# A change to a kernel

A Trainium2 kernel in Tile for eight cores. Each change is traced through the code before it is run; then its result is given, and at the end why.

## The inputs

From the reference program:

~~~python
kernel_name = 'mk_xattn_ffn_d2_seqx_r8_54e696'
~~~

The reference program's inputs, by name, type and shape, before any split over the cores:

~~~text
x: bfloat16 [32, 128, 128]
ctx_1024: bfloat16 [32, 128, 128]
L0_xattn_w_q: bfloat16 [128, 128]
L0_xattn_b_q: bfloat16 [128]
L0_xattn_w_k: bfloat16 [128, 128]
L0_xattn_b_k: bfloat16 [128]
L0_xattn_w_v: bfloat16 [128, 128]
L0_xattn_b_v: bfloat16 [128]
L0_xattn_w_o: bfloat16 [128, 128]
L0_xattn_b_o: bfloat16 [128]
L0_ffn_gate_w: bfloat16 [8, 128]
L0_ffn_expert_w: bfloat16 [8, 128, 128]
L1_xattn_Wq: bfloat16 [128, 128]
L1_xattn_bq: bfloat16 [128]
L1_xattn_Wk: bfloat16 [128, 128]
L1_xattn_bk: bfloat16 [128]
L1_xattn_Wv: bfloat16 [128, 128]
L1_xattn_bv: bfloat16 [128]
L1_xattn_Wo: bfloat16 [128, 128]
L1_xattn_bo: bfloat16 [128]
L1_ffn_router_w: bfloat16 [128, 8]
L1_ffn_gate_proj: bfloat16 [8, 128, 352]
L1_ffn_up_proj: bfloat16 [8, 128, 352]
L1_ffn_down_proj: bfloat16 [8, 352, 128]
~~~

## The kernel

This version passes the check below.

~~~python
import heapq
import numpy as np
import concourse.bass as bass
import concourse.tile as tile
from concourse import mybir
from concourse.replica_groups import PhysicalAddress, get_dma_mask_from_physical, logical_to_physical_core_id
BF = mybir.dt.bfloat16
FH = mybir.dt.float16
F32 = mybir.dt.float32
U32 = mybir.dt.uint32
ACTF = mybir.ActivationFunctionType
ALU = mybir.AluOpType
PSUM = bass.MemoryType.PSUM
NB = 4
P = 128
H = 16
DH = 8
E = 8
F = 352
SCALE = float(1.0 / np.sqrt(8.0))
def input_shard_spec():
    ax = ("core_a", "core_b", "hbm")
    return {"x": (ax, None, None), "ctx_1024": (ax, None, None)}
def kernel(tc, ins, outs):
    nc = tc.nc
    out = outs[0]
    x_d, ctx_d = ins["x"], ins["ctx_1024"]
    hm = ((np.arange(P)[:, None] // DH) % 4 == np.arange(4)[None, :]).astype(np.float32)
    cst_d = nc.inline_tensor(np.concatenate([hm, np.tile(np.arange(8, dtype=np.float32), (P, 1))], axis=1), "c_f32")
    with (
        tc.tile_pool(name="const", bufs=1) as cp,
        tc.tile_pool(name="work", bufs=4) as wp,
        tc.tile_pool(name="ps", bufs=8, space=PSUM) as ps,
    ):
        def gen(shape, dt=F32):
            return ps.tile(shape, dt, name="g", tag="g")
        def wk(shape, dt, name, bufs=None):
            if bufs is None:
                return wp.tile(shape, dt, name=name, tag=name)
            return wp.tile(shape, dt, name=name, tag=name, bufs=bufs)
        cx = cp.tile([P, NB, P], BF, name="cx")
        nc.scalar.dma_start(out=cx[:], in_=ctx_d.rearrange("b t d -> t b d"))
        xb = cp.tile([P, NB, P], BF, name="xb")
        nc.sync.dma_start(out=xb[:], in_=x_d.rearrange("b t d -> t b d"))
        w0 = cp.tile([P, 4, P], BF, name="w0")
        names0 = ["L0_xattn_w_q", "L0_xattn_w_k", "L0_xattn_w_v", "L0_xattn_w_o"]
        nc.scalar.dma_start(out=w0[:, 1, :], in_=ins[names0[1]][:, :])
        cst = cp.tile([P, 12], F32, name="cst")
        nc.sync.dma_start(out=cst[:], in_=cst_d[:])
        hmask = cst[:, 0:4]
        iota8 = cst[:, 4:12]
        nc.sync.dma_start(out=w0[:, 0, :], in_=ins[names0[0]][:, :])
        nc.sync.dma_start(out=w0[:, 2, :], in_=ins[names0[2]][:, :])
        nc.sync.dma_start(out=w0[:, 3, :], in_=ins[names0[3]][:, :])
        bo = cp.tile([P, 2, P], BF, name="bo")
        nc.sync.dma_start(out=bo[:, 0, :], in_=ins["L0_xattn_b_o"][:].partition_broadcast(P))
        gw = cp.tile([E, P], BF, name="gw")
        nc.sync.dma_start(out=gw[:], in_=ins["L0_ffn_gate_w"][:, :])
        ew = cp.tile([P, E, P], BF, name="ew")
        nc.sync.dma_start(out=ew[:], in_=ins["L0_ffn_expert_w"].rearrange("e f h -> f e h"))
        w1 = cp.tile([P, 4, P], BF, name="w1")
        for i, n in enumerate(["L1_xattn_Wq", "L1_xattn_Wk", "L1_xattn_Wv", "L1_xattn_Wo"]):
            nc.sync.dma_start(out=w1[:, i, :], in_=ins[n][:, :])
        nc.sync.dma_start(out=bo[:, 1, :], in_=ins["L1_xattn_bo"][:].partition_broadcast(P))
        rw = cp.tile([P, E], BF, name="rw")
        nc.sync.dma_start(out=rw[:], in_=ins["L1_ffn_router_w"][:, :])
        wg = cp.tile([P, E * F + 32], BF, name="wg")
        wu = cp.tile([P, E * F + 32], BF, name="wu")
        nc.sync.dma_start(out=wg[:, :E * F].rearrange("d (e f) -> d e f", e=E),
                          in_=ins["L1_ffn_gate_proj"].rearrange("e d f -> d e f"))
        nc.sync.dma_start(out=wu[:, :E * F].rearrange("d (e f) -> d e f", e=E),
                          in_=ins["L1_ffn_up_proj"].rearrange("e d f -> d e f"))
        wd = cp.tile([P, E, 3, P], BF, name="wd")
        dn = ins["L1_ffn_down_proj"]
        nc.sync.dma_start(out=wd[:, :, 0, :], in_=dn[:, 0:128, :].rearrange("e f d -> f e d"))
        nc.sync.dma_start(out=wd[:, :, 1, :], in_=dn[:, 128:256, :].rearrange("e f d -> f e d"))
        nc.sync.dma_start(out=wd[:96, :, 2, :], in_=dn[:, 256:352, :].rearrange("e f d -> f e d"))
        if True:
            zero = cp.tile([P, 512], BF, name="zero")
            idb = cp.tile([P, P], BF, name="idb")
            idh = cp.tile([P, P], FH, name="idh")
            mhalf = cp.tile([P, NB], F32, name="mhalf")
            pb = cp.tile([P, 4], BF, name="pb")
            pbf = cp.tile([P, 4], F32, name="pbf")
            nc.vector.memset(zero[:], 0.0)
            nc.vector.memset(idb[:], 1.0)
            nc.vector.memset(mhalf[:], -0.5)
            nc.gpsimd.affine_select(out=idb[:], in_=idb[:], pattern=[[-1, P]], compare_op=ALU.is_equal, fill=0.0,
                                    base=0, channel_multiplier=1)
            for i, n in enumerate(["L0_xattn_b_q", "L0_xattn_b_v", "L1_xattn_bq", "L1_xattn_bv"]):
                nc.gpsimd.dma_start(out=pb[:, i:i + 1], in_=ins[n][:].unsqueeze(1))
            nc.vector.tensor_copy(idh[:], idb[:])
            warm = gen([P, 512])
            for _ in range(7):
                nc.tensor.matmul(warm[:], lhsT=zero[:, 0:P], rhs=zero[:], start=True, stop=True)
            cxT = cp.tile([P, NB, P], BF, name="cxT")
            w0T = cp.tile([P, 4, P], BF, name="w0T")
            W = [[w0T[:, i, :] for i in range(4)], [w1[:, i, :] for i in range(4)]]
            xn0 = cp.tile([P, NB, P], FH, name="xn0")
            xnT = cp.tile([P, NB, P], FH, name="xnT")
            mv0 = cp.tile([P, NB, 2], F32, name="mv0")
            rs0 = cp.tile([P, NB], F32, name="rs0")
            KT, V = [None] * 2, [None] * 2
            KT[0] = cp.tile([P, 4, NB * P], FH, name="ktm0")
            KT[1] = cp.tile([P, 4, NB * P], FH, name="ktm1")
            V[0] = cp.tile([P, NB, H, DH + 1], FH, name="v0")
            V[1] = cp.tile([P, NB, H, DH + 1], FH, name="v1")
            def stats0(b):
                st = wk([P, 6], F32, "st")
                nc.vector.bn_stats(out=st[:], in_=xb[:, b, :])
                nc.vector.bn_aggr(out=mv0[:, b, :], in_=st[:])
            def rstd0(b0, b1):
                nc.vector.tensor_scalar(rs0[:, b0:b1], mv0[:, b0:b1, 1], 1e-5, None, ALU.add)
                nc.gpsimd.tensor_tensor(rs0[:, b0:b1], rs0[:, b0:b1], mhalf[:, b0:b1], ALU.pow)
            def norm0(b):
                nc.vector.tensor_scalar(xn0[:, b, :], xb[:, b, :], mv0[:, b, 0:1], rs0[:, b:b + 1], ALU.subtract, ALU.mult)
            def transposed(src_aps, ident, dt):
                tp = gen([P, len(src_aps), P], dt)
                for i, s in enumerate(src_aps):
                    nc.tensor.transpose(tp[:, i, :], s, ident)
                return tp
            stats0(0)
            rstd0(0, 1)
            t_cx = transposed([cx[:, b, :] for b in range(NB)], idb[:], BF)
            nc.scalar.copy(cxT[:], t_cx[:])
            t_wk = transposed([w0[:, 1, :]], idb[:], BF)
            nc.vector.tensor_copy(w0T[:, 1:2, :], t_wk[:])
            t_wq = transposed([w0[:, 0, :]], idb[:], BF)
            nc.vector.tensor_copy(w0T[:, 0:1, :], t_wq[:])
            g_k = gen([P, NB * P])
            nc.tensor.matmul(g_k[:], lhsT=W[0][1], rhs=cxT[:].rearrange("p b t -> p (b t)"), start=True, stop=True)
            norm0(0)
            t_x0 = transposed([xn0[:, 0, :]], idh[:], FH)
            def keys0(lo, hi):
                for j in range(2):
                    nc.scalar.mul(KT[0][:, j, lo:hi], g_k[:, lo:hi], hmask[:, j:j + 1])
                for j in range(2, 4):
                    nc.vector.tensor_scalar(KT[0][:, j, lo:hi], g_k[:, lo:hi], hmask[:, j:j + 1], None, ALU.mult)
            keys0(0, P)
            nc.vector.tensor_copy(xnT[:, 0:1, :], t_x0[:])
            nc.gpsimd.tensor_copy(pbf[:, 0:2], pb[:, 0:2])
            for b in range(1, NB):
                stats0(b)
            rstd0(1, 4)
            t_wv = transposed([w0[:, 2, :]], idb[:], BF)
            nc.scalar.copy(w0T[:, 2:3, :], t_wv[:])
            t_wo = transposed([w0[:, 3, :]], idb[:], BF)
            keys0(P, NB * P)
            rall = cp.tile([P, 2, NB, H], F32, name="rall")
            ones = cp.tile([P, 1], F32, name="ones")
            nc.vector.memset(ones[:], 1.0)
            state = {"exp": 0, "router": 0}
            def need(*keys):
                while not all(state.get(k) for k in keys):
                    yield None, 0.05
            def setup1():
                nc.gpsimd.memset(V[0][:, :, :, DH:DH + 1], 1.0)
                g = gen([P, NB, H, DH])
                for b in range(NB):
                    nc.tensor.matmul(g[:, b, :, :].rearrange("p h d -> p (h d)"), lhsT=cxT[:, b, :], rhs=W[0][2],
                                     start=True, stop=True)
                yield "P", 0.4
                nc.vector.tensor_copy(V[0][:, :, :, 0:DH], g[:])
                state["v0"] = 1
                yield "V", 0.6
                for b in range(1, NB):
                    norm0(b)
                    yield "V", 0.22, "run"
                t_x = transposed([xn0[:, b, :] for b in range(1, NB)], idh[:], FH)
                yield "P", 0.2
                nc.vector.tensor_copy(xnT[:, 1:NB, :], t_x[:])
                state["xnT"] = 1
                yield "V", 0.3
                nc.scalar.copy(w0T[:, 3:4, :], t_wo[:])
                state["wo"] = 1
                yield "A", 0.2
            ewT = cp.tile([P, E, P], BF, name="ewT")
            gwT = cp.tile([P, E], BF, name="gwT")
            cmask = cp.tile([P, P], BF, name="cmask")
            def setup2():
                yield None, 2.0
                tp = gen([P, E], BF)
                nc.tensor.transpose(tp[:], gw[:], idb[:E, :E])
                nc.vector.tensor_copy(gwT[:], tp[:])
                state["gw"] = 1
                nc.gpsimd.memset(cmask[:], 0.0)
                nc.gpsimd.affine_select(out=cmask[:], in_=cmask[:], pattern=[[1, P]], compare_op=ALU.is_ge, fill=-1e30,
                                        base=0, channel_multiplier=-1)
                nc.gpsimd.tensor_copy(pbf[:, 2:4], pb[:, 2:4])
                nc.gpsimd.memset(every[:], 0.0)
                state["cc"] = comm.__enter__()
                nc.gpsimd.memset(wg[:, E * F:], 0.0)
                nc.gpsimd.memset(wu[:, E * F:], 0.0)
                yield "G", 4.0, "bg"
                for k in range(2):
                    tp = gen([P, 4, P], BF)
                    for i in range(4):
                        nc.tensor.transpose(tp[:, i, :], ew[:, 4 * k + i, :], idb[:])
                    yield "P", 0.45
                    nc.vector.tensor_copy(ewT[:, 4 * k:4 * k + 4, :], tp[:])
                    state["ew%d" % k] = 1
                    yield "V", 0.33
                kt = cp.tile([P, NB * P], FH, name="kt1")
                g = gen([P, NB * P])
                nc.tensor.matmul(g[:], lhsT=W[1][1], rhs=cxT[:].rearrange("p b t -> p (b t)"), start=True, stop=True)
                yield "P", 0.43
                nc.scalar.copy(kt[:], g[:])
                yield "A", 0.48
                for j in range(4):
                    nc.vector.tensor_scalar(KT[1][:, j, :], kt[:], hmask[:, j:j + 1], None, ALU.mult)
                    yield "V", 0.26
                nc.gpsimd.memset(V[1][:, :, :, DH:DH + 1], 1.0)
                g = gen([P, NB, H, DH])
                for b in range(NB):
                    nc.tensor.matmul(g[:, b, :, :].rearrange("p h d -> p (h d)"), lhsT=cxT[:, b, :], rhs=W[1][2],
                                     start=True, stop=True)
                yield "P", 0.43
                nc.scalar.copy(V[1][:, :, :, 0:DH], g[:])
                state["kv1"] = 1
                yield "A", 0.48
            def layernorm(src, dst):
                st = wk([P, 6], F32, "st")
                nc.vector.bn_stats(out=st[:], in_=src)
                mv = wk([P, 2], F32, "mv")
                yield "V", 0.2
                nc.vector.bn_aggr(out=mv[:], in_=st[:])
                yield "V", 0.08
                rs = wk([P, 1], F32, "rs")
                nc.gpsimd.tensor_scalar(rs[:], mv[:, 1:2], 1e-5, None, ALU.add)
                nc.gpsimd.tensor_tensor(rs[:], rs[:], mhalf[:, 0:1], ALU.pow)
                yield "G", 0.78
                nc.vector.tensor_scalar(dst, src, mv[:, 0:1], rs[:], ALU.subtract, ALU.mult)
                yield "V", 0.3
            def attention(l, b, xT, exact):
                q = gen([P, P])
                nc.tensor.matmul(q[:], lhsT=W[l][0], rhs=xT, start=True, stop=True)
                yield "P", 0.06
                qT = wk([P, P], FH, "qT")
                if l == 0:
                    nc.vector.tensor_scalar(qT[:], q[:], pbf[:, 2 * l:2 * l + 1], None, ALU.add)
                    yield "V", 0.26
                else:
                    nc.scalar.activation(qT[:], q[:], ACTF.Identity, bias=pbf[:, 2 * l:2 * l + 1])
                    yield "A", 0.25
                pr = wk([P, H, P], BF, "pr")
                if exact:
                    px = wk([P, H, P], FH, "px", 1)
                    sx = wk([P, 4, P], F32, "sx", 1)
                    mx = wk([P, H], F32, "mx", 1)
                    for g4 in range(4):
                        r = slice(32 * g4, 32 * g4 + 32)
                        s = gen([P, 4, P])
                        if l == 1:
                            nc.tensor.matmul(s[:], lhsT=cmask[:], rhs=idb[:].unsqueeze(1).broadcast_to([P, 4, P]),
                                             start=True, stop=False, skip_group_check=True)
                        nc.tensor.matmul(s[:], lhsT=qT[r, :], rhs=KT[l][r, :, b * P:(b + 1) * P],
                                         start=(l == 0), stop=True, skip_group_check=True)
                        m4 = mx[:, 4 * g4:4 * g4 + 4]
                        nc.vector.tensor_reduce(out=m4, in_=s[:], axis=mybir.AxisListType.X, op=ALU.max)
                        nc.vector.tensor_tensor(sx[:], s[:], m4.unsqueeze(2).broadcast_to([P, 4, P]), ALU.subtract)
                        nc.scalar.activation(px[:, 4 * g4:4 * g4 + 4, :], sx[:], ACTF.Exp, scale=SCALE)
                        tp = gen([P, 4, P], FH)
                        for j in range(4):
                            nc.tensor.transpose(tp[:, j, :], px[:, 4 * g4 + j, :], idh[:])
                        nc.vector.tensor_copy(pr[:, 4 * g4:4 * g4 + 4, :], tp[:])
                else:
                    ss = []
                    for g4 in range(4):
                        s = gen([P, 4, P])
                        if l == 1 and g4 >= 2:
                            nc.tensor.matmul(s[:], lhsT=idb[:], rhs=cmask[:].unsqueeze(1).broadcast_to([P, 4, P]),
                                             start=True, stop=False, skip_group_check=True)
                        ss.append(s)
                    for j in range(4):
                        for g4 in range(4):
                            r = slice(32 * g4, 32 * g4 + 32)
                            nc.tensor.matmul(ss[g4][:, j, :], lhsT=KT[l][r, j, b * P:(b + 1) * P], rhs=qT[r, :],
                                             start=(l == 0 or g4 < 2), stop=True, skip_group_check=True)
                    yield "P", 0.35 + 0.5 * l
                    for g4 in range(4):
                        ph = pr[:, 4 * g4:4 * g4 + 4, :]
                        nc.scalar.activation(ph, ss[g4][:], ACTF.Exp, scale=0.5 * SCALE)
                        yield ("A", 0.48, "run") if g4 < 3 else ("A", 0.48)
                        if l == 1 and g4 < 2:
                            nc.gpsimd.affine_select(out=ph, in_=ph, pattern=[[0, 4], [1, P]], compare_op=ALU.is_ge, fill=0.0,
                                                    base=0, channel_multiplier=-1)
                            yield "G", 0.58, "bg"
                yield from need("kv1" if l else "v0")
                o = gen([P, H, DH + 1])
                for h in range(H):
                    nc.tensor.matmul(o[:, h, :], lhsT=pr[:, h, :], rhs=V[l][:, b, h, :], start=True, stop=True)
                yield "P", 0.45
                rc = rall[:, l, b, :]
                nc.vector.reciprocal(rc, o[:, :, DH])
                on = wk([P, H, DH], FH, "on")
                if l == 1:
                    state["att"] += 1
                nc.vector.tensor_tensor(on[:], o[:, :, 0:DH], rc.unsqueeze(2).broadcast_to([P, H, DH]), ALU.mult)
                yield "V", 0.5
                tp = gen([P, P], FH)
                nc.tensor.transpose(tp[:], on[:].rearrange("p h d -> p (h d)"), idh[:])
                y = gen([P, P])
                nc.tensor.matmul(y[:], lhsT=idb[:], rhs=bo[:, l, :], start=True, stop=False)
                if l == 0:
                    nc.tensor.matmul(y[:], lhsT=idb[:], rhs=xb[:, b, :], start=False, stop=False)
                yield "P", 0.18
                oT = wk([P, P], FH, "oT")
                if l == 0:
                    nc.vector.tensor_scalar(oT[:], tp[:], pbf[:, 2 * l + 1:2 * l + 2], None, ALU.add)
                    yield "V", 0.2
                else:
                    nc.scalar.activation(oT[:], tp[:], ACTF.Identity, bias=pbf[:, 2 * l + 1:2 * l + 2])
                    yield "A", 0.25
                yield from need("wo")
                nc.tensor.matmul(y[:], lhsT=oT[:], rhs=W[l][3], start=False, stop=True)
                yield "P", 0.06
                return y
            def transpose1(src, dst):
                tp = gen([P, P], FH)
                nc.tensor.transpose(tp[:], src, idh[:])
                yield "P", 0.06
                nc.scalar.copy(dst, tp[:])
                yield "A", 0.16
            def diagonals(w8):
                dg = wk([P, E, P], FH, "dg")
                for k in range(2):
                    nc.gpsimd.affine_select(out=dg[:, 4 * k:4 * k + 4, :], in_=w8[:, 4 * k:4 * k + 4].unsqueeze(2).broadcast_to([P, 4, P]),
                                            pattern=[[0, 4], [-1, P]], compare_op=ALU.is_equal, fill=0.0, base=0, channel_multiplier=1)
                    yield ("G", 0.58, "run") if k == 0 else ("G", 0.58)
                return dg
            x3 = cp.tile([P, NB, P], F32, name="x3")
            flag = cp.tile([1, 1], mybir.dt.int32, name="flag")
            state["att"] = 0
            x3nT = cp.tile([P, NB, P], FH, name="x3nT")
            xw = [cp.tile([P, E, 2, P], FH, name="xw%d" % i) for i in range(2)]
            fin = cp.tile([P, NB, P], BF, name="fin")
            def batch(b, exact=False):
                if b:
                    yield from need("xnT")
                y = yield from attention(0, b, xnT[:, b, :], exact)
                x1 = wk([P, P], F32, "x1")
                nc.scalar.copy(x1[:], y[:])
                yield "A", 0.16, "bg"
                xn = wk([P, P], FH, "xn")
                yield from layernorm(y[:], xn[:])
                xT = wk([P, P], FH, "xT")
                yield from transpose1(xn[:], xT[:])
                yield from need("gw", "ew0", "ew1")
                gs = gen([P, E])
                nc.tensor.matmul(gs[:], lhsT=xT[:], rhs=gwT[:], start=True, stop=True)
                yield "P", 0.05
                m8 = wk([P, 8], F32, "m8")
                nc.vector.max(out=m8[:], in_=gs[:])
                yield "V", 0.08
                i8 = wk([P, 8], U32, "i8")
                nc.vector.max_index(out=i8[:], in_max=m8[:], in_values=gs[:])
                ys = wk([P, E, P], FH, "xe")
                yv = []
                for k in range(2):
                    g = gen([P, 4, P])
                    nc.tensor.matmul(g[:].rearrange("p e t -> p (e t)"), lhsT=xT[:],
                                     rhs=ewT[:, 4 * k:4 * k + 4, :].rearrange("p e t -> p (e t)"), start=True, stop=True)
                    yv.append(g)
                yield "P", 0.43, "bg"
                yield "V", 0.08
                oh = wk([P, E], FH, "oh")
                nc.vector.tensor_tensor(oh[:], iota8, i8[:, 0:1].broadcast_to([P, E]), ALU.is_equal)
                yield "V", 0.08
                nc.scalar.copy(ys[:, 0:4, :], yv[0][:])
                yield "A", 0.48, "bg"
                nc.vector.tensor_copy(ys[:, 4:8, :], yv[1][:])
                yield "V", 0.6, "bg"
                dg = yield from diagonals(oh[:])
                y = gen([P, P])
                nc.tensor.matmul(y[:], lhsT=idh[:], rhs=xn[:], start=True, stop=False)
                for e in range(E):
                    nc.tensor.matmul(y[:], lhsT=dg[:, e, :], rhs=ys[:, e, :], start=False, stop=(e == E - 1))
                yield "P", 0.5
                x2 = wk([P, P], F32, "x2")
                nc.vector.tensor_tensor(x2[:], y[:], x1[:], ALU.add)
                yield "V", 0.2
                xn = wk([P, P], FH, "xn")
                yield from layernorm(x2[:], xn[:])
                xT = wk([P, P], FH, "xT")
                yield from transpose1(xn[:], xT[:])
                yield from need("kv1")
                y = yield from attention(1, b, xT[:], exact)
                nc.vector.tensor_tensor(x3[:, b, :], y[:], x2[:], ALU.add)
                yield "V", 0.2
                state["exp"] += 1
                xn = wk([P, P], FH, "xn")
                yield from layernorm(x3[:, b, :], xn[:])
                yield from transpose1(xn[:], x3nT[:, b, :])
                rs = gen([P, E])
                nc.tensor.matmul(rs[:], lhsT=x3nT[:, b, :], rhs=rw[:], start=True, stop=True)
                yield "P", 0.05
                m8 = wk([P, 8], F32, "m8")
                nc.vector.max(out=m8[:], in_=rs[:])
                yield "V", 0.08
                i8 = wk([P, 8], U32, "i8")
                nc.vector.max_index(out=i8[:], in_max=m8[:], in_values=rs[:])
                df = wk([P, 2], F32, "df")
                nc.vector.tensor_tensor(df[:, 0:1], m8[:, 0:1], m8[:, 1:2], ALU.subtract)
                yield "V", 0.2
                nc.scalar.activation(df[:, 1:2], df[:, 0:1], ACTF.Tanh, scale=0.5)
                yield "A", 0.1, "bg"
                oh2 = wk([P, 2, E], F32, "oh2")
                nc.vector.tensor_tensor(oh2[:], iota8.unsqueeze(1).broadcast_to([P, 2, E]),
                                        i8[:, 0:2].unsqueeze(2).broadcast_to([P, 2, E]), ALU.is_equal)
                hd = wk([P, 2, E], F32, "hd")
                nc.gpsimd.tensor_tensor(hd[:, 0, :], oh2[:, 0, :], oh2[:, 1, :], ALU.subtract)
                nc.gpsimd.tensor_tensor(hd[:, 1, :], oh2[:, 0, :], oh2[:, 1, :], ALU.add)
                yield "V", 0.1
                yield "G", 0.35
                w8f = wk([P, E], F32, "w8f")
                nc.vector.scalar_tensor_tensor(w8f[:], hd[:, 0, :], df[:, 1:2], hd[:, 1, :], ALU.mult, ALU.add)
                w8 = wk([P, E], FH, "w8")
                nc.vector.tensor_scalar(w8[:], w8f[:], 0.5, None, ALU.mult)
                yield "V", 0.3
                dg = yield from diagonals(w8[:])
                for k in range(2):
                    g = gen([P, 4, P])
                    nc.tensor.matmul(g[:].rearrange("p e t -> p (e t)"), lhsT=xn[:],
                                     rhs=dg[:, 4 * k:4 * k + 4, :].rearrange("p e t -> p (e t)"), start=True, stop=True)
                    yield "P", 0.22
                    dst = xw[b // 2][:, 4 * k:4 * k + 4, b % 2, :]
                    if k == 0:
                        nc.scalar.copy(dst, g[:])
                        yield "A", 0.48, "bg"
                    else:
                        nc.vector.tensor_copy(dst, g[:])
                        yield "V", 0.6
                state["router"] += 1
            def guard():
                while state["att"] < NB:
                    yield None, 0.3
                ra = rall[:].rearrange("p l b h -> p (l b h)")
                bad = cp.tile([P, P], F32, name="bad")
                bc = cp.tile([P, 1], F32, name="bc")
                nc.vector.tensor_scalar(bad[:], ra, 1e12, None, ALU.is_lt)
                nc.vector.scalar_tensor_tensor(bad[:], ra, 1e-20, bad[:], ALU.is_gt, ALU.mult, accum_out=bc[:])
                yield "V", 0.6
                g = gen([1, 1])
                nc.tensor.matmul(g[:], lhsT=bc[:], rhs=ones[:], start=True, stop=True)
                yield "P", 0.1
                nc.vector.tensor_copy(flag[:], g[:])
                yield "V", 0.1
                state["flagged"] = 1
                state["flag"] = nc.values_load(flag[0:1, 0:1], engines=[mybir.EngineType.PE, mybir.EngineType.Activation, mybir.EngineType.DVE, mybir.EngineType.Pool], min_val=0, max_val=P * P)
            def moe(hf):
                while state["exp"] < NB or state["router"] < 2 * hf + 2 or (hf and not state.get("half")):
                    yield None, 0.3
                yield from experts(hf)
                if hf == 0:
                    yield from need("flagged")
                    with tc.If(state["flag"] < P * P + 1):
                        for b in range(NB):
                            for _ in batch(b, True):
                                pass
                        for _ in experts(0):
                            pass
                    state["half"] = 1
                send(hf)
            def experts(hf):
                xT = x3nT[:, 2 * hf:2 * hf + 2, :].rearrange("p b t -> p (b t)")
                pend = None
                y = None
                def down(u, hh):
                    for k in range(2):
                        e, i = divmod(2 * u + k, 3)
                        kk = 96 if i == 2 else 128
                        for t in range(2):
                            nc.tensor.matmul(y[:, t, :], lhsT=hh[:kk, k, 128 * t:128 * t + 128], rhs=wd[:kk, e, i, :],
                                             start=(u == 0 and k == 0 and t == 0), stop=(u == 11 and k == 1), skip_group_check=True)
                for u in range(12):
                    gp = gen([P, 2, 256])
                    for k in range(2):
                        e, i = divmod(2 * u + k, 3)
                        c = e * F + 128 * i
                        nc.tensor.matmul(gp[:, k, :], lhsT=wg[:, c:c + 128], rhs=xT, start=True, stop=True)
                    sg = wk([P, 2, 256], FH, "sg", 3)
                    nc.scalar.activation(sg[:], gp[:], ACTF.Silu)
                    up = gen([P, 2, 256])
                    for k in range(2):
                        e, i = divmod(2 * u + k, 3)
                        c = e * F + 128 * i
                        nc.tensor.matmul(up[:, k, :], lhsT=wu[:, c:c + 128],
                                         rhs=xw[hf][:, e, :, :].rearrange("p b t -> p (b t)"), start=True, stop=True)
                    yield "P", 0.55
                    hh = wk([P, 2, 256], FH, "hh", 4)
                    nc.vector.tensor_tensor(hh[:], up[:], sg[:], ALU.mult)
                    if pend is not None:
                        if y is None:
                            y = gen([P, 2, P])
                        down(*pend)
                        yield "P", 0.3
                    pend = (u, hh)
                down(*pend)
                nc.vector.tensor_tensor(fin[:, 2 * hf:2 * hf + 2, :], y[:], x3[:, 2 * hf:2 * hf + 2, :], ALU.add)
                yield "V", 0.4
            every = cp.tile([P, 2, 8, 2 * P], BF, name="every")
            def route(arm, src, dst):
                first = arm.logical - arm.logical % 8
                ps, pd = (logical_to_physical_core_id(first + r, arm.node_id_4, trn_type="TRN2") for r in (src, dst))
                return PhysicalAddress.from_phys(pd, node_id=arm.node_id_4), get_dma_mask_from_physical(ps, pd)
            def send(hf):
                for arm in tc.SwitchCoreId([mybir.EngineType.Pool]):
                    rank = arm.logical % 8
                    to, engines = route(arm, rank, 0)
                    state["cc"].remote_dma(every[:, hf, rank, :], fin[:, 2 * hf:2 * hf + 2, :].rearrange("p b d -> p (b d)"),
                                  remote_sem=state["cc"].sems[hf], pid=to.pnc, routing_id=to.rid, dma_engine_mask=engines)
                    if rank == 0:
                        n = sum(route(arm, r, 0)[1].bit_count() for r in range(8))
                        state["cc"].wait_inc(state["cc"].sems[hf], n, acquire=[every[:, hf]])
                eng = (nc.sync, nc.sync if hf == 0 else nc.scalar)
                for k in range(2):
                    eng[k].dma_start(out=out.rearrange("(r b) t d -> b t r d", r=8)[2 * hf + k],
                                     in_=every[:, hf, :, P * k:P * k + P])
            comm = tc.collective(replica_groups=[list(range(8))], shared_outs=[every[:]], sems=2)
            with tc.manual_schedule(engines={mybir.EngineType.PE, mybir.EngineType.Activation, mybir.EngineType.DVE, mybir.EngineType.Pool}):
                free = {"P": 0.0, "A": 0.0, "V": 0.0, "G": 0.0, None: 0.0}
                heap = [(0.0, 8, setup1()), (0.0, 9, setup2())] + [(2.0 * b, b, batch(b)) for b in range(NB)]
                heap += [(1.0, 9.5, guard()), (1.0, 10, moe(0)), (1.0, 11, moe(1))]
                heapq.heapify(heap)
                while heap:
                    t, k, gen_ = heapq.heappop(heap)
                    while state["exp"] < NB and free["P"] + 0.8 < t:
                        nc.tensor.matmul(warm[:], lhsT=zero[:, 0:P], rhs=zero[:], start=True, stop=True)
                        free["P"] += 0.5
                    try:
                        e, dt, *kind = next(gen_)
                    except StopIteration:
                        continue
                    done = (t if e is None else max(t, free[e])) + dt
                    free[e] = done
                    heapq.heappush(heap, (t if kind == ["bg"] else done if kind == ["run"] else done + 0.18, k, gen_))
        comm.__exit__(None, None, None)
~~~

## The check

Each version is built for the chip and then run in the instruction-level simulator with its race detector on. The run must end, and the outputs must be finite and agree with the reference within bounds. A version can fail by a data race, a semaphore race, a deadlock, NaN or inf, wrong values, a read of memory that it has not written, or a refusal by the build. The simulator fills memory that was never written with NaN and refuses most reads of bytes that still belong to an earlier tile. Tile gives a tile its slot at its first write; tiles of one tag take their slots in the order in which the code first writes them, while other ready work may be reordered; a deadlock over slots is found when the kernel is built. The race detector takes semaphore waits and drains, with what follows from them, as order. Queue order serves between TensorE's matmuls and transposes, except in the row-tile case below; on another engine it does not order a compute instruction's write after an earlier compute instruction's read, whatever the distance. It also counts as data races, when nothing orders them, two engines on one PSUM bank and 32-partition quadrant, reads included; two matmuls from different row tiles of one tiling mode into one bank and quadrant; and two Pool instructions in which different Q7 cores both read or both write the same 16 partitions, the cores being counted from each operand's start partition. A wait on an engine's compute instruction covers its earlier compute instructions. Most reads of SBUF or PSUM bytes last written under another tensor's name are refused, padding included.

## Change 1, to the kernel above

~~~diff
--- before.py
+++ after.py
@@ -1,4 +1,5 @@
 import heapq
+from types import SimpleNamespace
 import numpy as np
 import concourse.bass as bass
 import concourse.tile as tile
@@ -231,7 +232,7 @@
                 yield "G", 0.78
                 nc.vector.tensor_scalar(dst, src, mv[:, 0:1], rs[:], ALU.subtract, ALU.mult)
                 yield "V", 0.3
-            def attention(l, b, xT, exact):
+            def attention(l, B, xT, exact):
                 q = gen([P, P])
                 nc.tensor.matmul(q[:], lhsT=W[l][0], rhs=xT, start=True, stop=True)
                 yield "P", 0.06
@@ -253,7 +254,7 @@
                         if l == 1:
                             nc.tensor.matmul(s[:], lhsT=cmask[:], rhs=idb[:].unsqueeze(1).broadcast_to([P, 4, P]),
                                              start=True, stop=False, skip_group_check=True)
-                        nc.tensor.matmul(s[:], lhsT=qT[r, :], rhs=KT[l][r, :, b * P:(b + 1) * P],
+                        nc.tensor.matmul(s[:], lhsT=qT[r, :], rhs=B.K[l][r, :, :],
                                          start=(l == 0), stop=True, skip_group_check=True)
                         m4 = mx[:, 4 * g4:4 * g4 + 4]
                         nc.vector.tensor_reduce(out=m4, in_=s[:], axis=mybir.AxisListType.X, op=ALU.max)
@@ -274,7 +275,7 @@
                     for j in range(4):
                         for g4 in range(4):
                             r = slice(32 * g4, 32 * g4 + 32)
-                            nc.tensor.matmul(ss[g4][:, j, :], lhsT=KT[l][r, j, b * P:(b + 1) * P], rhs=qT[r, :],
+                            nc.tensor.matmul(ss[g4][:, j, :], lhsT=B.K[l][r, j, :], rhs=qT[r, :],
                                              start=(l == 0 or g4 < 2), stop=True, skip_group_check=True)
                     yield "P", 0.35 + 0.5 * l
                     for g4 in range(4):
@@ -288,9 +289,9 @@
                 yield from need("kv1" if l else "v0")
                 o = gen([P, H, DH + 1])
                 for h in range(H):
-                    nc.tensor.matmul(o[:, h, :], lhsT=pr[:, h, :], rhs=V[l][:, b, h, :], start=True, stop=True)
+                    nc.tensor.matmul(o[:, h, :], lhsT=pr[:, h, :], rhs=B.V[l][:, h, :], start=True, stop=True)
                 yield "P", 0.45
-                rc = rall[:, l, b, :]
+                rc = B.rc[l]
                 nc.vector.reciprocal(rc, o[:, :, DH])
                 on = wk([P, H, DH], FH, "on")
                 if l == 1:
@@ -302,7 +303,7 @@
                 y = gen([P, P])
                 nc.tensor.matmul(y[:], lhsT=idb[:], rhs=bo[:, l, :], start=True, stop=False)
                 if l == 0:
-                    nc.tensor.matmul(y[:], lhsT=idb[:], rhs=xb[:, b, :], start=False, stop=False)
+                    nc.tensor.matmul(y[:], lhsT=idb[:], rhs=B.xb, start=False, stop=False)
                 yield "P", 0.18
                 oT = wk([P, P], FH, "oT")
                 if l == 0:
@@ -332,12 +333,19 @@
             flag = cp.tile([1, 1], mybir.dt.int32, name="flag")
             state["att"] = 0
             x3nT = cp.tile([P, NB, P], FH, name="x3nT")
-            xw = [cp.tile([P, E, 2, P], FH, name="xw%d" % i) for i in range(2)]
+            xw = cp.tile([P, E, NB, P], FH, name="xw")
             fin = cp.tile([P, NB, P], BF, name="fin")
-            def batch(b, exact=False):
+            def operands(b):
+                c = slice(b * P, b * P + P)
+                return SimpleNamespace(xnT=xnT[:, b, :], xb=xb[:, b, :], K=[k[:, :, c] for k in KT], V=[v[:, b] for v in V],
+                                       rc=[rall[:, l, b, :] for l in range(2)],
+                                       x3=x3[:, b, :], x3nT=x3nT[:, b, :], xw=xw[:, :, b, :])
+            def batch(b, B=None):
+                exact = B is not None
                 if b:
                     yield from need("xnT")
-                y = yield from attention(0, b, xnT[:, b, :], exact)
+                B = B or operands(b)
+                y = yield from attention(0, B, B.xnT, exact)
                 x1 = wk([P, P], F32, "x1")
                 nc.scalar.copy(x1[:], y[:])
                 yield "A", 0.16, "bg"
@@ -384,15 +392,15 @@
                 xT = wk([P, P], FH, "xT")
                 yield from transpose1(xn[:], xT[:])
                 yield from need("kv1")
-                y = yield from attention(1, b, xT[:], exact)
-                nc.vector.tensor_tensor(x3[:, b, :], y[:], x2[:], ALU.add)
+                y = yield from attention(1, B, xT[:], exact)
+                nc.vector.tensor_tensor(B.x3, y[:], x2[:], ALU.add)
                 yield "V", 0.2
                 state["exp"] += 1
                 xn = wk([P, P], FH, "xn")
-                yield from layernorm(x3[:, b, :], xn[:])
-                yield from transpose1(xn[:], x3nT[:, b, :])
+                yield from layernorm(B.x3, xn[:])
+                yield from transpose1(xn[:], B.x3nT)
                 rs = gen([P, E])
-                nc.tensor.matmul(rs[:], lhsT=x3nT[:, b, :], rhs=rw[:], start=True, stop=True)
+                nc.tensor.matmul(rs[:], lhsT=B.x3nT, rhs=rw[:], start=True, stop=True)
                 yield "P", 0.05
                 m8 = wk([P, 8], F32, "m8")
                 nc.vector.max(out=m8[:], in_=rs[:])
@@ -423,7 +431,7 @@
                     nc.tensor.matmul(g[:].rearrange("p e t -> p (e t)"), lhsT=xn[:],
                                      rhs=dg[:, 4 * k:4 * k + 4, :].rearrange("p e t -> p (e t)"), start=True, stop=True)
                     yield "P", 0.22
-                    dst = xw[b // 2][:, 4 * k:4 * k + 4, b % 2, :]
+                    dst = B.xw[:, 4 * k:4 * k + 4, :]
                     if k == 0:
                         nc.scalar.copy(dst, g[:])
                         yield "A", 0.48, "bg"
@@ -446,7 +454,7 @@
                 nc.vector.tensor_copy(flag[:], g[:])
                 yield "V", 0.1
                 state["flagged"] = 1
-                state["flag"] = nc.values_load(flag[0:1, 0:1], engines=[mybir.EngineType.PE, mybir.EngineType.Activation, mybir.EngineType.DVE, mybir.EngineType.Pool], min_val=0, max_val=P * P)
+                state["flag"] = nc.values_load(flag[0:1, 0:1], min_val=0, max_val=2 * P * P)
             def moe(hf):
                 while state["exp"] < NB or state["router"] < 2 * hf + 2 or (hf and not state.get("half")):
                     yield None, 0.3
@@ -454,13 +462,55 @@
                 if hf == 0:
                     yield from need("flagged")
                     with tc.If(state["flag"] < P * P + 1):
-                        for b in range(NB):
-                            for _ in batch(b, True):
-                                pass
-                        for _ in experts(0):
-                            pass
+                        again()
                     state["half"] = 1
                 send(hf)
+            def again():
+                sb = lambda shape, dt, name: cp.tile(shape, dt, name="again_" + name)
+                B = SimpleNamespace(xnT=sb([P, P], FH, "xnT"), xb=sb([P, P], BF, "xb"), x3=sb([P, P], F32, "x3"),
+                                    x3nT=sb([P, P], FH, "x3nT"), xw=sb([P, E, P], FH, "xw"),
+                                    K=[sb([P, 4, P], FH, "k%d" % l) for l in range(2)],
+                                    V=[sb([P, H, DH + 1], FH, "v%d" % l) for l in range(2)],
+                                    rc=[sb([P, H], F32, "rc%d" % l) for l in range(2)])
+                A = SimpleNamespace(**{k: [v[:] for v in t] if isinstance(t, list) else t[:] for k, t in vars(B).items()})
+                cpy = nc.vector.tensor_copy
+                with tc.For_i(0, NB, 1) as i:
+                    one = lambda t: t[:, bass.ds(i, 1), :].rearrange("p b d -> p (b d)")
+                    cpy(A.xnT, one(xnT))
+                    cpy(A.xb, one(xb))
+                    for l in range(2):
+                        cpy(A.K[l], KT[l][:, :, bass.ds(i * P, P)])
+                        cpy(A.V[l], V[l][:, bass.ds(i, 1), :, :].rearrange("p b h d -> p (b h) d"))
+                    for _ in batch(0, A):
+                        pass
+                    cpy(one(x3), A.x3)
+                    cpy(one(x3nT), A.x3nT)
+                    cpy(xw[:, :, bass.ds(i, 1), :].rearrange("p e b d -> p e (b d)"), A.xw)
+                acc = sb([P, 2, P], F32, "acc")
+                g1, u1 = sb([P, 384], BF, "g1"), sb([P, 384], BF, "u1")
+                d1, w1 = sb([P, 3, P], BF, "d1"), sb([P, 2 * P], FH, "w1")
+                cpy(acc[:], x3[:, 0:2, :])
+                with tc.For_i(0, E, 1) as e:
+                    cpy(g1[:], wg[:, bass.ds(e * F, 384)])
+                    cpy(u1[:], wu[:, bass.ds(e * F, 384)])
+                    cpy(d1[:, 0:2, :], wd[:, bass.ds(e, 1), 0:2, :].rearrange("p e i d -> p (e i) d"))
+                    cpy(d1[:96, 2, :], wd[:96, bass.ds(e, 1), 2, :].rearrange("p e d -> p (e d)"))
+                    cpy(w1[:], xw[:, bass.ds(e, 1), 0:2, :].rearrange("p e b d -> p (e b d)"))
+                    y = gen([P, 2, P])
+                    for i in range(3):
+                        kk = 96 if i == 2 else 128
+                        gu = gen([P, 2, 256])
+                        nc.tensor.matmul(gu[:, 0, :], lhsT=g1[:, 128 * i:128 * i + 128],
+                                         rhs=x3nT[:, 0:2, :].rearrange("p b t -> p (b t)"), start=True, stop=True)
+                        nc.tensor.matmul(gu[:, 1, :], lhsT=u1[:, 128 * i:128 * i + 128], rhs=w1[:], start=True, stop=True)
+                        sg = wk([P, 2, 256], FH, "sg", 3)
+                        nc.scalar.activation(sg[:, 0, :], gu[:, 0, :], ACTF.Silu)
+                        nc.vector.tensor_tensor(sg[:, 1, :], gu[:, 1, :], sg[:, 0, :], ALU.mult)
+                        for t in range(2):
+                            nc.tensor.matmul(y[:, t, :], lhsT=sg[:kk, 1, 128 * t:128 * t + 128], rhs=d1[:kk, i, :],
+                                             start=(i == 0 and t == 0), stop=(i == 2), skip_group_check=True)
+                    nc.vector.tensor_tensor(acc[:], y[:], acc[:], ALU.add)
+                cpy(fin[:, 0:2, :], acc[:])
             def experts(hf):
                 xT = x3nT[:, 2 * hf:2 * hf + 2, :].rearrange("p b t -> p (b t)")
                 pend = None
@@ -485,7 +535,7 @@
                         e, i = divmod(2 * u + k, 3)
                         c = e * F + 128 * i
                         nc.tensor.matmul(up[:, k, :], lhsT=wu[:, c:c + 128],
-                                         rhs=xw[hf][:, e, :, :].rearrange("p b t -> p (b t)"), start=True, stop=True)
+                                         rhs=xw[:, e, 2 * hf:2 * hf + 2, :].rearrange("p b t -> p (b t)"), start=True, stop=True)
                     yield "P", 0.55
                     hh = wk([P, 2, 256], FH, "hh", 4)
                     nc.vector.tensor_tensor(hh[:], up[:], sg[:], ALU.mult)
~~~

### Trace

1. The hunks in order:
 - An import of `SimpleNamespace`.
 - `attention(l, B, xT, exact)` takes keys, values, `rc` and `xb` from a bundle `B`.
 - `xw` goes from two tiles to one `[P, E, NB, P]`.
 - `operands(b)` builds the static bundle; `batch(b, B=None)` is exact when `B` is given, and writes `B.x3`, `B.x3nT`, `B.xw`.
 - `values_load` loses its engine list, and `max_val` becomes `2 * P * P`.
 - The body of the `If` becomes `again()`: staging tiles in `cp`, a `For_i` over NB batches, a `For_i` over E experts, PSUM tag `g`, work tags those of `batch` plus `sg`.
 - `experts` reads `xw[:, e, 2*hf:2*hf+2, :]`.

2. Is the new code executed? `bad` counts 128 columns on 128 partitions, so the flag is at most 16384. The condition is `state["flag"] < P * P + 1`, that is below 16385, so the branch is taken. The range 0..32768 admits 16384. Everything in `again()` therefore counts towards the result.

3. Static bundle, b = 2: `c = slice(256, 384)`; `K` is `[P, 4, 128]`, and `B.K[l][r, j, :]` equals the old `KT[l][r, j, 256:384]`. `v[:, b]` is `[P, 16, 9]`, and `[:, h, :]` matches the old index. `rc` is `rall[:, l, 2, :]`, which `guard` reads. `xw[:, :, 2, :]` sliced 0:4 is `[P, 4, P]`, the shape of `g`. For b > 0 the wait on `xnT` stays in front. Same bytes as before.

4. One `xw` in place of two: `experts(0)` reads batches 0:2 while batches 2 and 3 may still write theirs. The offsets are disjoint, since the batch index is its own dimension. A coarser overlap test would only add an edge from earlier to later code. In `experts` the operand is `[P, 2, P]` at e*512 + 256*hf, contiguous 256 elements, so the rearrange is legal.

5. Are batches in flight when `again()` is emitted, holding slots? `moe(0)` begins at `exp` = 4 and `router` >= 2, then `experts(0)` emits twelve units of about 0.55 + 0.3 plus gaps on the modelled clock. Batches 2 and 3 have about 4 left after `exp`, so their generators end first. `moe(1)` waits for `half`, set after the `If`. No half-used work tile should be standing then.

6. First loop, names and shapes. `A` turns each tile into an AP. Trip i = 0: `cpy(A.xnT, one(xnT))` copies `[P, 1, 128]` merged to `[P, 128]`, FH to FH; `xb` BF to BF. `KT[l][:, :, ds(i*P, P)]` is `[P, 4, 128]` into `[P, 4, P]`. `V` becomes `[P, 16, 9]`, including its column of ones. Trip 2 starts keys at 256; trip 3 ends at 512, the tile's width. All are Vector copies SBUF to SBUF from partition 0.

7. `batch(0, A)` inside: `exact` is True and `if b` is skipped, but `xnT` was filled long before. Every `need` key (`v0`, `wo`, `gw`, `ew0`, `ew1`, `kv1`) is already set, as `exp` reached 4 through them, so no Python loop spins. `A.rc[l]` is written by `reciprocal` before its read. `A.x3` is written by the `x3` add before `layernorm`, `A.x3nT` by `transpose1` before the router matmul, and both halves of `A.xw` by k = 0 and k = 1. Then the three copies out write batch i. No staging byte is read unwritten.

8. Does trip i+1 overwrite staging while trip i still reads it? `cpy(A.xnT, ...)` follows a matmul reading `A.xnT`. The default `For_i` back edge drains and crosses an all-engine barrier before branching, so those readers have ended.

9. Engines: the barrier involves all five engines, so SyncE must enter the branch too. The old list named four; without the list the flag is loaded for SyncE as well. That closes the possible hang where SyncE skips the barrier. Whether a loop may stand inside `manual_schedule` is not visible in the printed lines.

10. Slots in a trip: one `batch` takes three `xn` of four, two each of `xT`, `m8`, `i8`, `dg`; `px`, `sx`, `mx` have one buffer, reused by attention 1 after attention 0 has ended. PSUM: the long holders are `y`, two `yv`, `gs`; below eight. A barrier ends each trip with readers finished.

11. Exact attention: `rhs=B.K[l][r, :, :]` is 32 partitions by 512 columns, out `[P, 4, P]`, one 2 KiB bank. The mask matmul remains `start=True` ahead of the `start=False` product. Only the key source changed, and the product is the same.

12. Second loop, bounds: e = 0 reads `wg` 0:384; e = 4 reads 1408:1792; e = 7 reads 2464:2848, and the width is 8*352 + 32 = 2848, whose tail is memset in `setup2`. For i = 2, columns 352..383 are the next expert's or zero, giving rows 96..127, dropped by `kk = 96`. `d1[:96, 2, :]` is the only part of that slab read. `w1` local to `again` hides the outer tile, but `W` already holds its APs.

13. PSUM there: `gu` is 2 KiB, its two halves from two `start=True` matmuls; the Trainium skill's PSUM page says `first_mm` clears bits and not data, so half 0 survives. `y` gets `start` only at i = 0, t = 0; at t = 1 the bits are clear, so it overwrites, and i = 1, 2 add. `gu` and `y` are separate banks, so nothing clears `y`'s bits. The multiply has one PSUM input, `gu[:, 1, :]`; `y + acc` has one too.

14. Does ScalarE read `gu[:, 0, :]` while TensorE fills half 1 of the same bank? Both are one tile; Tile serializes two engines on one bank of a tensor, and the Vector multiply follows through `sg[:, 0, :]`.

15. Values: `acc` starts from the fresh `x3[:, 0:2]`, gains eight experts, and goes to `fin[:, 0:2]` before `send(0)`. That is the sum of `experts(0)` in fp32; each expert's three slabs add in PSUM.

16. Space: staging adds about 6.0 KiB and the second phase 3.75 KiB per partition. The large holdings (`wg`, `wu`, `wd`, `xw`, `every`, `pr` and the rest) come to roughly 110 KiB, far below 208 KiB.

17. Weighing: no fault is met. The riskiest access is the register-offset read of `wg` and `wu` at e = 7, closed by the 32-column pad; next the loop in the branch, closed for SyncE by the all-engine `values_load`. What remains is builder behaviour around a loop under manual scheduling. The forecast is a pass.

Verdict before the run: it passes the check (chance of passing: 75 in 100).

### Result

The version passed the check.

## Why change 1 passed

A near version read memory that it had not written, or went out of bounds:

~~~text
concourse.bass_interp.WorkerFailure: Worker process crashed during simulation: 1 (exit code 1), 2 (exit code 1), 3 (exit code 1), 4 (exit code 1), 5 (exit code 1), 6 (exit code 1), 7 (exit code 1), 8 (exit code 1)
Worker 1 raised RuntimeError: Attempt to read data for sbuf tensor wd_132 (id: 17) accessed memory that's partially uninitialized
(The other workers' errors are in this exception's `raised`, and on stderr.)
~~~

From that version to this one:

~~~diff
--- before.py
+++ after.py
@@ -455,5 +455,5 @@
                 yield "V", 0.1
                 state["flagged"] = 1
-                state["flag"] = nc.values_load(flag[0:1, 0:1], engines=[mybir.EngineType.PE, mybir.EngineType.Activation, mybir.EngineType.DVE, mybir.EngineType.Pool], min_val=0, max_val=P * P)
+                state["flag"] = nc.values_load(flag[0:1, 0:1], min_val=0, max_val=2 * P * P)
             def moe(hf):
                 while state["exp"] < NB or state["router"] < 2 * hf + 2 or (hf and not state.get("half")):
@@ -494,5 +494,6 @@
                     cpy(g1[:], wg[:, bass.ds(e * F, 384)])
                     cpy(u1[:], wu[:, bass.ds(e * F, 384)])
-                    cpy(d1[:], wd[:, bass.ds(e, 1), :, :].rearrange("p e i d -> p (e i) d"))
+                    cpy(d1[:, 0:2, :], wd[:, bass.ds(e, 1), 0:2, :].rearrange("p e i d -> p (e i) d"))
+                    cpy(d1[:96, 2, :], wd[:96, bass.ds(e, 1), 2, :].rearrange("p e d -> p (e d)"))
                     cpy(w1[:], xw[:, bass.ds(e, 1), 0:2, :].rearrange("p e b d -> p (e b d)"))
                     y = gen([P, 2, P])
~~~

The place most likely to break is the copy of one expert's down weights into `d1`. `wd` is `[P, E, 3, P]`, but its third slab is loaded only by `nc.sync.dma_start(out=wd[:96, :, 2, :], ...)`, because 352 - 256 leaves 96 rows. Nothing printed writes partitions 96 to 127 of slab 2.

The near version copied `wd[:, bass.ds(e, 1), :, :]`, all 128 partitions of all three slabs, so at e = 0 it already read 32 unwritten rows. The message names it: `wd_132` "accessed memory that's partially uninitialized". That no matmul uses those rows did not help; the copy itself is the read.

This version splits the copy: slabs 0 and 1 whole, then `cpy(d1[:96, 2, :], wd[:96, bass.ds(e, 1), 2, :]...)`. The consumer stays inside it: `kk = 96 if i == 2 else 128` bounds both `sg[:kk, ...]` and `d1[:kk, i, :]`. The earlier `experts` also read `wd[:kk, e, i, :]`, so the fault came only with whole-slab staging.

The neighbouring 384-column copies are safe because `wg` and `wu` have 32 extra columns, memset in `setup2`: 7 * 352 + 384 = 2848, the tile's width. The deciding rule is the checker's refusal of unwritten bytes, shown by the message.

On a chip. No chip run of this version is shown, and a pass in the simulator leaves that open.

The trace in hindsight. The forecast was right. Step 12 came nearest: it saw that `d1[:96, 2, :]` is all that is read, but did not say that `wd[96:, :, 2, :]` is never written, and step 17 named other accesses as riskiest.

Step 5, "about 4 left after `exp`": the yields there sum to about 4.9 without the background ones, and about 7.7 with sixteen gaps of 0.18; the twelve units take about 14, so its conclusion stands.

Step 16, "roughly 110 KiB": the holdings without staging are about 119 KiB, still far from the limit.

Step 9's all-engine barrier is the default back edge of `For_i`. That the four-engine list would hang there is not shown: the near version kept that list and got past the first loop to the copy of `wd`, though it was not run through to the end. The pass settles the doubt about a loop inside `manual_schedule`.

To carry over. When a loop body stages a slice of a resident weight tile, compare the slice with what the loading DMAs wrote, ragged last slab included; a copy reads rows that a bounded matmul never touched.
